# A change to a kernel

A Trainium2 kernel in raw Bass. Each change is traced through the code before it is run; then its result is given, and at the end why.

## The inputs

From the reference program:

~~~python
kernel_name = 'mk_cond_resid_d2_seqx_r4_488e15'
~~~

The reference program's inputs, by name, type and shape:

~~~text
x: float32 [4, 512, 256]
cond_1024: float32 [4, 256]
L0_cond_base_up: float32 [256, 256]
L0_cond_base_down: float32 [256, 256]
L0_cond_ln_gamma: float32 [256]
L0_cond_ln_beta: float32 [256]
L0_cond_W1: float32 [256, 256]
L0_cond_bias1: float32 [256]
L0_cond_W2: float32 [256, 8192]
L0_cond_bias2: float32 [8192]
L1_cond_Wx: float32 [256, 256]
L1_cond_Wh: float32 [256, 256]
L1_cond_b: float32 [256]
~~~

## The kernel

This version passes the check below. Parts that the changes do not touch are left out, as marked.

~~~python
from contextlib import ExitStack
import concourse.bass as bass
from concourse import mybir
F32 = mybir.dt.float32
BF16 = mybir.dt.bfloat16
ALU = mybir.AluOpType
ACT = mybir.ActivationFunctionType
AX = mybir.AxisListType
P = 128
RANK = 8
LN_EPS = 1e-5
TS = 16
PAIR = 2 * TS
NPART = 3
def adaptive_lowrank_then_recurrence(nc, x, cond, base_up, base_down, ln_gamma, ln_beta, W1, bias1, W2,
                                     bias2, Wx, Wh, b_rnn, out):
    B, T, D = x.shape
    K2 = D // P
    NTYPE = 4
    A1, B1, A2, B2 = range(NTYPE)
    Q = B * RANK
    WCOL = D * RANK
    CH = 512
    NCH = WCOL // CH
    NTT = T // P
    NTILE = T // TS
    NPAIR = NTILE // 2
# ... lines 28 to 33 stand in the diff
        def sb(name, shape, dt=F32):
            return ctx.enter_context(nc.sbuf_tensor(name, shape, dt))
        def sem(name):
            return ctx.enter_context(nc.semaphore(name))
        bank = [ctx.enter_context(nc.psum_tensor(f"bank{i}", [P, 512], F32)) for i in range(8)]
        cond_sb = sb("cond_sb", [B, D])
        gamma_sb = sb("gamma_sb", [B, D])
        beta_sb = sb("beta_sb", [B, D])
        w1_sb = sb("w1_sb", [P, K2, D])
        bias1_sb = sb("bias1_sb", [P, K2])
        bias2_sb = sb("bias2_sb", [NTYPE, WCOL])
        w2_sb = sb("w2_sb", [P, K2, NTYPE, WCOL])
        x_sb = sb("x_sb", [P, B, NTT, D])
        up_sb = sb("up_sb", [P, K2, D])
        down_sb = sb("down_sb", [P, K2, D])
        wx_sb = sb("wx_sb", [P, K2, D])
        wh_sb = sb("wh_sb", [P, K2, D])
        b_rows = sb("b_rows", [NPART, D])
        zeros = sb("zeros", [P, P])
        ident = sb("ident", [P, P])
        sel3 = sb("sel3", [P, P // RANK, RANK])
        rmask = sb("rmask", [P, RANK])
        bmask = sb("bmask", [P, B])
        quadrant = sb("quadrant", [NTYPE, NTYPE, Q])
# ... lines 58 to 62 left out
        cn = sb("cn", [B, D])
        eps_sb = sb("eps_sb", [B, 1])
        cT = sb("cT", [P, K2, B])
        gT = sb("gT", [P, K2, B])
# ... lines 67 to 72 stand in the diff
        upT = sb("upT", [P, K2, D])
# ... lines 74 to 80 stand in the diff
        wres = sb("wres", [P, 2, K2, D])
        b_part = sb("b_part", [NPART, 2, D], BF16)
        b_res = sb("b_res", [NPART, 2, D])
        b3 = sb("b3", [NPART, NPART, D])
# ... lines 85 to 92 stand in the diff
        y_sb = sb("y_sb", [P, K2, B, PAIR])
        o_sb = sb("o_sb", [P, D])
        h_hi = h_ring.bitcast(BF16).rearrange("p k s (b w) -> p k s b w", w=2)[:, :, :, :, 1]
        h_start_hi = h_start[:].bitcast(BF16).rearrange("p k (b w) -> p k b w", w=2)[:, :, :, 1]
        r_hi = r_ring[:].bitcast(BF16).rearrange("p k s (b w) -> p k s b w", w=2)[:, :, :, :, 1]
        ld_cond = sem("ld_cond")
# ... lines 99 to 105 stand in the diff
        ld_b = sem("ld_b")
        ld_rnn = sem("ld_rnn")
        const_ready = sem("const_ready")
        pool_step = sem("pool_step")
        dve_step = sem("dve_step")
        quadrant_ready = sem("quadrant_ready")
        var_ready = sem("var_ready")
        std_ready = sem("std_ready")
        cn_ready = sem("cn_ready")
        condT_ready = sem("condT_ready")
# ... lines 116 to 122 stand in the diff
        tr_moved = sem("tr_moved")
# ... lines 124 to 142 stand in the diff
        pad_ready = sem("pad_ready")
        xp1_ready = sem("xp1_ready")
        xr_ready = sem("xr_ready")
        xp2_ready = sem("xp2_ready")
        xp3_ready = sem("xp3_ready")
        h_ready = sem("h_ready")
# ... lines 149 to 151 left out
        y_ready = sem("y_ready")
        yT_ready = sem("yT_ready")
        o_ready = sem("o_ready")
# ... lines 155 to 168 stand in the diff
            return h_start[:, k] if pair == 0 and s == 0 else h_ring[:, k, slot(pair, s - 1)]
# ... lines 170 to 200 stand in the diff
                    sp.dma_start(out[b, bass.ds(done_pair * PAIR, PAIR), :],
                                 o_sb[PAIR * b:PAIR * (b + 1), :]).then_inc(out_done, 16)
            def output(pair, first, last):
                if not first:
                    write_pair(pair - 1)
                if last:
                    write_pair(pair)
            over_pairs(output)
            sp.wait_ge(out_done, 16 * B * NPAIR)
        @block.gpsimd
        def _(pool):
            nc.gpsimd.memset(zeros[:], 0.0).then_inc(pool_step, 1)
            nc.gpsimd.memset(ones[:], 1.0).then_inc(const_ready, 1)
            nc.gpsimd.memset(b3h[:], 0.0).then_inc(pool_step, 1)
            nc.gpsimd.memset(eps_sb[:], LN_EPS).then_inc(const_ready, 1)
            pool.wait_ge(pool_step, 2)
# ... lines 217 to 223 left out
            nc.gpsimd.tensor_copy(quadrant[:], ident[0:NTYPE, 0:NTYPE].unsqueeze(2).broadcast_to(
                [NTYPE, NTYPE, Q])).then_inc(quadrant_ready, 1)
            count = [2]
            def then_wait(ins):
                count[0] += 1
                ins.then_inc(pool_step, 1)
                pool.wait_ge(pool_step, count[0])
            def parts(src, dst):
                then_wait(nc.gpsimd.tensor_copy(dst[0][:], src[:]))
                then_wait(nc.gpsimd.tensor_tensor(wres[:, 0], src[:], dst[0][:], ALU.subtract))
                then_wait(nc.gpsimd.tensor_copy(dst[1][:], wres[:, 0]))
                then_wait(nc.gpsimd.tensor_tensor(wres[:, 1], wres[:, 0], dst[1][:], ALU.subtract))
                return nc.gpsimd.tensor_copy(dst[2][:], wres[:, 1])
            nc.gpsimd.memset(h_start[:, :, B:W], 0.0).then_inc(pad_ready, 1)
            nc.gpsimd.memset(r_ring[:, :, :, B:W], 0.0).then_inc(pad_ready, 1)
            nc.gpsimd.memset(l_ring[:, :, :, B:W], 0.0).then_inc(pad_ready, 1)
            pool.wait_ge(ld_b, 16)
            then_wait(nc.gpsimd.tensor_copy(b_part[:, 0], b_rows[:]))
            then_wait(nc.gpsimd.tensor_tensor(b_res[:, 0], b_rows[:], b_part[:, 0], ALU.subtract))
            then_wait(nc.gpsimd.tensor_copy(b_part[:, 1], b_res[:, 0]))
            then_wait(nc.gpsimd.tensor_tensor(b_res[:, 1], b_res[:, 0], b_part[:, 1], ALU.subtract))
            row = ident[0:NPART, 0:NPART]
            then_wait(nc.gpsimd.tensor_scalar(b3[:, 0], b_part[:, 0], row[:, 0:1], None, ALU.mult))
            then_wait(nc.gpsimd.tensor_scalar(b3[:, 1], b_part[:, 1], row[:, 1:2], None, ALU.mult))
            then_wait(nc.gpsimd.tensor_scalar(b3[:, 2], b_res[:, 1], row[:, 2:3], None, ALU.mult))
            then_wait(nc.gpsimd.tensor_tensor(b3[:, 0], b3[:, 0], b3[:, 1], ALU.add))
            nc.gpsimd.tensor_tensor(b3h[0:NPART], b3[:, 0], b3[:, 2], ALU.add).then_inc(bp_ready, 1)
            pool.wait_ge(ld_rnn, 32)
# ... lines 252 to 302 stand in the diff
            def move_rows(done_pair):
                act.wait_ge(yT_ready, K2 * (done_pair + 1))
# ... lines 305 to 325 stand in the diff
        @block.vector
        def _(dve):
            steps = [0]
            def then_wait(ins):
                steps[0] += 1
                ins.then_inc(dve_step, 1)
                dve.wait_ge(dve_step, steps[0])
            dve.wait_ge(ld_cond, 16)
            then_wait(nc.vector.bn_stats(stats[:], cond_sb[:]))
            nc.vector.bn_aggr(mv[:], stats[:]).then_inc(var_ready, 1)
            dve.wait_ge(std_ready, 1)
            then_wait(nc.vector.reciprocal(rstd[:], std[:]))
            then_wait(nc.vector.tensor_scalar(cn[:], cond_sb[:], mv[:, 0:1], rstd[:], ALU.subtract, ALU.mult))
            dve.wait_ge(ld_gb, 32)
            then_wait(nc.vector.tensor_tensor(cn[:], cn[:], gamma_sb[:], ALU.mult))
            nc.vector.tensor_tensor(cn[:], cn[:], beta_sb[:], ALU.add).then_inc(cn_ready, 1)
            dve.wait_ge(const_ready, 4)
            nc.vector.tensor_reduce(rmask[:], sel3[:].rearrange("p q r -> p r q"), AX.X, ALU.add)
            then_wait(nc.vector.tensor_reduce(bmask[:], sel3[:].rearrange("p (j b) r -> p b j r", b=B), AX.XY,
                                              ALU.add))
            dve.wait_ge(cT_psum, 1)
            nc.vector.tensor_copy(cT[:].rearrange("p k b -> p (k b)"),
                                  bank[7][:, 16:16 + K2 * B]).then_inc(cT_ready, 1)
            dve.wait_ge(g_ready, 2)
            nc.vector.tensor_copy(gRep[:], gT[:].unsqueeze(3).broadcast_to([P, K2, B, RANK])).then_inc(grep_ready, 1)
            DC = CH // RANK
            def keep_rank(h, c):
                rows = slice(Q * min(HALVES[h]), Q * min(HALVES[h]) + 2 * Q)
                dve.wait_ge(w_ready[h], c + 1)
                tmp = wmul[rows, c % 2].rearrange("p (d r) -> p d r", r=RANK)
# ... lines 356 to 394 stand in the diff
                                        ALU.subtract).then_inc(xr_ready, 1)
# ... lines 396 to 402 stand in the diff
            def output_sum(p, col0, in_pair):
                if p == 0 and not (isinstance(in_pair, int) and in_pair == 0):
                    dve.wait_ge(yT_ready, K2 * in_pair)
                for k in range(K2):
                    last = nc.vector.tensor_tensor(
                        y_sb[:, k, :, TS * p:TS * (p + 1)],
# ... lines 409 to 417 stand in the diff
                                                state_hi_before(pair, s, k)[:, 0:B],
                                                ALU.subtract).then_inc(r_ready, 1)
                    for k in range(K2):
                        dve.wait_ge(r_ready, 2 * PAIR * pair + 2 * s + k + 1)
# ... lines 422 to 469 stand in the diff
                    for j in HALVES[h]:
                        last = nc.tensor.matmul(bank[c][Q * j:Q * (j + 1), :],
                                                gRep[:, k].rearrange("p b r -> p (b r)"),
# ... lines 473 to 556 stand in the diff
                if halves[0] == 0 and pairs[0] == (0, 0):
                    nc.tensor.matmul(zb, b3h[:, P * m:P * (m + 1)], ones[:], start=True, stop=False,
                                     skip_group_check=True)
                for k in halves:
                    for w, v in pairs:
                        rhs = xp[v][:, k].rearrange("p (t q b) -> p t q b", q=2, b=B)[:, :, q, :]
                        nc.tensor.matmul(zb, wxp[w][:, k, P * m:P * (m + 1)], rhs, start=False, stop=False,
                                         skip_group_check=True)
            def output_transpose(done_pair, n):
                if n == 0:
                    pe.wait_ge(y_ready, 2 * done_pair + 2)
                    if not (isinstance(done_pair, int) and done_pair == 0):
# ... lines 569 to 577 stand in the diff
                        n = B if stop else W
                        return nc.tensor.matmul(zbank(p, q, m)[:, col0:col0 + n], whp[part][:, k, P * m:P * (m + 1)],
                                                rhs[:, 0:n],
                                                start=False, stop=stop, skip_group_check=True)
                    for k in range(K2):
                        pe.wait_ge(h_ready, done + k + 1)
                        for m in range(K2):
                            for part in range(NPART):
                                product(part, k, m, state_hi_before(pair, s, k))
                    pe.wait_ge(r_ready, done + 1)
# ... lines 588 to 590 left out
                    pe.wait_ge(r_ready, done + 2)
                    for part in range(2):
                        product(part, 1, 0, r_hi[:, 1, q, :])
                    pe.wait_ge(l_ready, done + 1)
                    product(0, 0, 0, l_ring[:, 0, q, :])
                    pe.wait_ge(l_ready, done + 2)
                    product(0, 1, 0, l_ring[:, 1, q, :], stop=True).then_inc(z_ready, 1)
                    for part in range(2):
                        product(part, 1, 1, r_hi[:, 1, q, :])
                    product(0, 0, 1, l_ring[:, 0, q, :])
# ... lines 601 to 614 stand in the diff
            pe.wait_ge(wxp_ready, 1)
            pe.wait_ge(bp_ready, 1)
            for arrived, pairs in ((xp1_ready, PAIRS6[0:3]), (xp2_ready, PAIRS6[3:5]), (xp3_ready, PAIRS6[5:6])):
                pe.wait_ge(arrived, 1)
                for q in range(2):
                    for m in range(K2):
                        input_products(0, q, m, range(K2), pairs)
# ... lines 622 to 642 left out
~~~

## The check

Each version is built for the chip and then run in the instruction-level simulator with its race detector on. The run must end, and the outputs must be finite and agree with the reference within bounds. A version can fail by a data race, a semaphore race, a deadlock, NaN or inf, wrong values, a read of memory that it has not written, or a refusal by the build. The simulator fills memory that was never written with NaN and refuses most reads of bytes that still belong to an earlier tile.

## Change 1, to the kernel above

~~~diff
--- before.py
+++ after.py
@@ -28,6 +28,8 @@
     RING = 2 * PAIR
     TC = TS * B
     W = 52
+    HQ = P // 2
+    WARM = 16
     assert B * PAIR == P
     assert Q == 32 and K2 == 2 and D == 256 and T == 512 and NCH == 4
     with ExitStack() as ctx:
@@ -67,6 +69,8 @@
         gRep = sb("gRep", [P, K2, B, RANK])
         wmul = sb("wmul", [P, 2, CH])
         fac = sb("fac", [P, D])
+        a2T = sb("a2T", [P, K2, Q])
+        b1T = sb("b1T", [P, K2, Q])
         facm = sb("facm", [P, B, D])
         b1m = sb("b1m", [Q, B, D])
         b2s = sb("b2s", [P, D])
@@ -74,7 +78,10 @@
         wd = sb("wd", [P, B, K2, D])
         wu = sb("wu", [P, B, K2, D])
         xT = sb("xT", [P, K2, B, T])
-        midT = x_sb[:].rearrange("p b n d -> p b (n d)").rearrange("p b (k t) -> p b k t", k=K2)
+        u_sb = sb("u_sb", [P, B, P])
+        v_sb = sb("v_sb", [Q, 2, B, HQ])
+        mid0 = sb("mid0", [P, K2, B, P])
+        mid_fill = sb("mid_fill", [P, K2, P])
         x2T = sb("x2T", [P, K2, T * B])
         whp = [sb(f"whp{i}", [P, K2, D], BF16) for i in range(NPART)]
         wxp = [sb(f"wxp{i}", [P, K2, D], BF16) for i in range(NPART)]
@@ -85,8 +92,8 @@
         b3h = sb("b3h", [P, D], BF16)
         xp = [sb(f"xp{i}", [P, K2, TC], BF16) for i in range(NPART)]
         x_res = sb("x_res", [P, K2, TC])
-        h_ring = w2_sb[:, 0].rearrange("p j n -> p (j n)")[:, 0:K2 * RING * W].rearrange(
-            "p (k s w) -> p k s w", k=K2, w=W)
+        h_ring = w2_sb[:, :, A2:].rearrange("p k j n -> p k (j n)")[:, :, 0:RING * W].rearrange(
+            "p k (s w) -> p k s w", w=W)
         h_start = sb("h_start", [P, K2, W])
         r_ring = sb("r_ring", [P, K2, 2, W])
         l_ring = sb("l_ring", [P, K2, 2, W], BF16)
@@ -99,7 +106,7 @@
         ld_gb = sem("ld_gb")
         ld_w1 = sem("ld_w1")
         ld_bias2 = sem("ld_bias2")
-        ld_x = [sem(f"ld_x{b}") for b in range(B)]
+        ld_x = [sem(f"ld_x{n}") for n in range(NTT)]
         ld_down = sem("ld_down")
         ld_up = sem("ld_up")
         ld_w2 = [[[sem(f"ld_w2_{h}_{c}_{k}") for k in range(K2)] for c in range(NCH)] for h in range(2)]
@@ -116,7 +123,6 @@
         cT_psum = sem("cT_psum")
         cT_ready = sem("cT_ready")
         hpre_ready = sem("hpre_ready")
-        h0_ready = sem("h0_ready")
         g_ready = sem("g_ready")
         grep_ready = sem("grep_ready")
         tr_ready = sem("tr_ready")
@@ -124,19 +130,30 @@
         upT_psum = sem("upT_psum")
         upT_ready = sem("upT_ready")
         w_ready = [sem(f"w_ready{h}") for h in range(2)]
-        a2_ready = sem("a2_ready")
-        b1_ready = sem("b1_ready")
-        b2_ready = sem("b2_ready")
-        wd_psum = sem("wd_psum")
-        wd_ready = sem("wd_ready")
-        wu_psum = sem("wu_psum")
-        wu_ready = sem("wu_ready")
+        fac_ready = [sem(f"fac_ready{h}") for h in range(2)]
+        a2T_psum = sem("a2T_psum")
+        a2T_ready = sem("a2T_ready")
+        b1T_psum = sem("b1T_psum")
+        b1T_ready = sem("b1T_ready")
+        u_psum = sem("u_psum")
+        u_ready = sem("u_ready")
+        v_psum = sem("v_psum")
+        v_ready = sem("v_ready")
         mid_psum = sem("mid_psum")
         mid_ready = sem("mid_ready")
         up_psum = sem("up_psum")
-        x2_ready = sem("x2_ready")
         x2_first = sem("x2_first")
         x2_rest = sem("x2_rest")
+        a2m_ready = sem("a2m_ready")
+        b1m_ready = sem("b1m_ready")
+        low_psum = sem("low_psum")
+        low_moved = sem("low_moved")
+        rows_psum = sem("rows_psum")
+        rows_moved = sem("rows_moved")
+        fmid_psum = sem("fmid_psum")
+        fmid_ready = sem("fmid_ready")
+        fup_psum = sem("fup_psum")
+        x2_fill = sem("x2_fill")
         whp_ready = sem("whp_ready")
         wxp_ready = sem("wxp_ready")
         bp_ready = sem("bp_ready")
@@ -155,14 +172,6 @@
         out_done = sem("out_done")
         block = ctx.enter_context(nc.Block())
         HALVES = ((A2, B2), (A1, B1))
-        def tr_bank(g):
-            return bank[4 + g % 2]
-        def low_bank(b):
-            return bank[6 + b % 2]
-        def mid_bank(b, m):
-            return bank[4 + 2 * (b % 2) + m]
-        def up_bank(b, n):
-            return bank[2 * b + n]
         def slot(pair, s):
             return (PAIR * pair + s) % RING
         def state_before(pair, s, k):
@@ -170,31 +179,45 @@
         def state_hi_before(pair, s, k):
             return h_start_hi[:, k] if pair == 0 and s == 0 else h_hi[:, k, slot(pair, s - 1)]
         SUMS, TURN, ROWS, PREFETCH = 3, 4, 5, 8
-        FIRST, PIECES, PIECE0 = 64, 2, 3
+        LOW, UNIT, ROWS_STEP = 1, 3, 12
+        NUNIT = B * (NTT - 1)
+        REST = {2: 2, 4: 5, 6: 6}
+        def unit_of(tile):
+            return 1 + (tile - UNIT) // B, (tile - UNIT) % B
+        def is_unit(tile):
+            return UNIT <= tile < UNIT + NUNIT
         def zbank(p, q, m):
             return bank[4 * p + 2 * q + m]
+        def low_out(tile, s):
+            return bank[4 * (1 - tile % 2) + 1 + s % 3][:, P:P + D]
+        def fmid_out(tile, m):
+            return bank[4 * (1 - tile % 2) + 1 + m][:, P:2 * P]
+        def fup_out(tile, n):
+            return bank[4 * (1 - tile % 2) + 3][:, P * (1 + n):P * (2 + n)]
+        def rows_out(tile):
+            return bank[4 * (1 - tile % 2) + 1][:, 2 * P:4 * P]
         def over_pairs(body):
             for pair in range(NPAIR):
                 body(pair, pair == 0, pair == NPAIR - 1)
         @block.sync
         def _(sp):
             w2v = W2.rearrange("(k p) (j n) -> k p j n", p=P, j=NTYPE)
-            def load_x(b):
-                sp.dma_start(x_sb[:, b], x[b].rearrange("(n p) d -> p n d", p=P)).then_inc(ld_x[b], 16)
+            def load_x(n):
+                sp.dma_start(x_sb[:, :, n], x[:, P * n:P * (n + 1)].rearrange("b p d -> p b d")).then_inc(ld_x[n], 16)
             def load_w2(h):
                 j = min(HALVES[h])
                 for c in range(NCH):
                     for k in range(K2):
                         sp.dma_start(w2_sb[:, k, j:j + 2, CH * c:CH * (c + 1)],
                                      w2v[k, :, j:j + 2, CH * c:CH * (c + 1)]).then_inc(ld_w2[h][c][k], 16)
+            load_x(0)
+            sp.dma_start(down_sb[:], base_down.rearrange("(k p) n -> p k n", p=P)).then_inc(ld_down, 16)
             load_w2(0)
-            load_x(1)
-            sp.dma_start(down_sb[:], base_down.rearrange("(k p) n -> p k n", p=P)).then_inc(ld_down, 16)
-            load_x(2)
-            load_x(3)
-            load_w2(1)
             sp.dma_start(wx_sb[:], Wx.rearrange("(k p) n -> p k n", p=P)).then_inc(ld_rnn, 16)
             sp.dma_start(wh_sb[:], Wh.rearrange("(k p) n -> p k n", p=P)).then_inc(ld_rnn, 16)
+            load_w2(1)
+            for n in range(1, NTT):
+                load_x(n)
             def write_pair(done_pair):
                 sp.wait_ge(o_ready, done_pair + 1)
                 for b in range(B):
@@ -252,51 +275,49 @@
             parts(wx_sb, wxp).then_inc(wxp_ready, 1)
             pool.wait_ge(wxp_ready, 1)
             parts(wh_sb, whp).then_inc(whp_ready, 1)
-            for h in range(2):
-                pool.wait_ge(w_ready[h], NCH)
+            pool.wait_ge(w_ready[0], NCH)
             nc.gpsimd.memset(h_ring[:, :, :, B:W], 0.0).then_inc(pad_ready, 1)
         @block.scalar
         def _(act):
             act.dma_start(cond_sb[:], cond).then_inc(ld_cond, 16)
+            act.dma_start(bias2_sb[:], bias2.rearrange("(j n) -> j n", j=NTYPE)).then_inc(ld_bias2, 16)
+            act.dma_start(w1_sb[:], W1.rearrange("(k p) n -> p k n", p=P)).then_inc(ld_w1, 16)
             act.dma_start(gamma_sb[:], ln_gamma.partition_broadcast(B)).then_inc(ld_gb, 16)
             act.dma_start(beta_sb[:], ln_beta.partition_broadcast(B)).then_inc(ld_gb, 16)
-            act.dma_start(bias2_sb[:], bias2.rearrange("(j n) -> j n", j=NTYPE)).then_inc(ld_bias2, 16)
-            act.dma_start(w1_sb[:], W1.rearrange("(k p) n -> p k n", p=P)).then_inc(ld_w1, 16)
             act.dma_start(bias1_sb[:], bias1.rearrange("(k p) -> p k", p=P),
                           allow_slow_non_contiguous=True).then_inc(ld_w1, 16)
-            act.dma_start(b_rows[:], b_rnn.partition_broadcast(NPART)).then_inc(ld_b, 16)
-            act.dma_start(x_sb[:, 0], x[0].rearrange("(n p) d -> p n d", p=P)).then_inc(ld_x[0], 16)
-            act.dma_start(up_sb[:], base_up.rearrange("(k p) n -> p k n", p=P)).then_inc(ld_up, 16)
             act.wait_ge(const_ready, 4)
             act.wait_ge(var_ready, 1)
             nc.scalar.activation(std[:], mv[:, 1:2], ACT.Sqrt, bias=eps_sb[:]).then_inc(std_ready, 1)
+            act.dma_start(up_sb[:], base_up.rearrange("(k p) n -> p k n", p=P)).then_inc(ld_up, 16)
+            act.dma_start(b_rows[:], b_rnn.partition_broadcast(NPART)).then_inc(ld_b, 16)
             act.wait_ge(condT_ready, 1)
             for m in range(K2):
                 nc.scalar.copy(h_start[:, m, 0:B], bank[7][:, B * m:B * (m + 1)]).then_inc(h_ready, 1)
-            def move_transposes(g):
-                act.wait_ge(tr_ready, g + 1)
-                nc.scalar.copy(xT[:, g % K2, g // K2, :], tr_bank(g)[:]).then_inc(tr_moved, 1)
+            for k in range(K2):
+                act.wait_ge(tr_ready, k + 1)
+                nc.scalar.copy(xT[:, k, :, 0:P], bank[6 - k][:].rearrange("p (b t) -> p b t", b=B)).then_inc(
+                    tr_moved, 1)
             act.wait_ge(hpre_ready, 1)
             act.wait_ge(ld_w1, 32)
             for m in range(K2):
                 nc.scalar.activation(gT[:, m, :], bank[7][:, 32 + B * m:32 + B * (m + 1)], ACT.Gelu,
                                      bias=bias1_sb[:, m:m + 1]).then_inc(g_ready, 1)
-            move_transposes(0)
-            move_transposes(1)
             act.wait_ge(upT_psum, 1)
             nc.scalar.copy(upT[:].rearrange("p k n -> p (k n)"), bank[6][:]).then_inc(upT_ready, 1)
-            for g in range(K2, B * K2):
-                move_transposes(g)
-            for b in range(B):
-                for m in range(K2):
-                    act.wait_ge(mid_psum, K2 * b + m + 1)
-                    nc.scalar.activation(midT[:, b, m, :], mid_bank(b, m)[:], ACT.Gelu).then_inc(mid_ready, 1)
+            act.wait_ge(a2T_psum, 1)
+            nc.scalar.copy(a2T[:].rearrange("p k q -> p (k q)"), bank[7][:, 64:64 + K2 * Q]).then_inc(a2T_ready, 1)
+            for m in range(K2):
+                act.wait_ge(mid_psum, m + 1)
+                nc.scalar.activation(mid0[:, m].rearrange("p b t -> p (b t)"), bank[4 + m][:], ACT.Gelu).then_inc(
+                    mid_ready, 1)
+            act.wait_ge(b1T_psum, 1)
+            nc.scalar.copy(b1T[:].rearrange("p k q -> p (k q)"), bank[7][:, 128:128 + K2 * Q]).then_inc(b1T_ready, 1)
             def x_part1(col0):
                 nc.scalar.copy(xp[0][:], x2T[:, :, bass.ds(col0, TC)]).then_inc(xp1_ready, 1)
             def x_part2(tile_no):
                 act.wait_ge(xr_ready, tile_no + 1)
                 nc.scalar.copy(xp[1][:], x_res[:]).then_inc(xp2_ready, 1)
-            act.wait_ge(x2_ready, K2 * (B - 1))
             act.wait_ge(x2_first, K2)
             x_part1(0)
             x_part2(0)
@@ -305,21 +326,38 @@
                 if not (isinstance(done_pair, int) and done_pair == 0):
                     act.wait_ge(out_done, 16 * B * done_pair)
                 nc.scalar.copy(o_sb[:], zbank(1, 0, 0)[:, D:2 * D]).then_inc(o_ready, 1)
+            def fill_mid(tile, m):
+                act.wait_ge(fmid_psum, K2 * (tile - UNIT) + m + 1)
+                nc.scalar.activation(mid_fill[:, m], fmid_out(tile, m), ACT.Gelu).then_inc(fmid_ready, 1)
+            def fill_rows(tile):
+                n, b = unit_of(tile + 1)
+                act.wait_ge(rows_psum, tile + 1 - UNIT + 1)
+                nc.scalar.copy(xT[:, :, b, P * n:P * (n + 1)],
+                               rows_out(tile).rearrange("p (k t) -> p k t", k=K2)).then_inc(rows_moved, 1)
             def states(pair, first, last):
                 for s in range(PAIR):
+                    tile, i = 2 * pair + s // TS, s % TS
                     for m in range(K2):
                         act.wait_ge(z_ready, 2 * PAIR * pair + 2 * s + m + 1)
                         zt = zbank(s // TS, s % 2, m)[:, B * (s % TS // 2):B * (s % TS // 2 + 1)]
                         nc.scalar.activation(h_ring[:, m, slot(pair, s), 0:B], zt, ACT.Tanh).then_inc(h_ready, 1)
                     if not (last and s >= TS):
-                        if s % TS == 0:
-                            if 2 * pair + s // TS > 2:
-                                act.wait_ge(y_ready, 2 * pair + s // TS - 2)
+                        if i == 0:
+                            if tile + 1 in REST:
+                                act.wait_ge(x2_rest, REST[tile + 1])
+                            if (tile + 1) % (P // TS) == 0:
+                                act.wait_ge(x2_fill, B * K2 * ((tile + 1) // (P // TS)))
+                            if tile > 2:
+                                act.wait_ge(y_ready, tile - 2)
                             x_part1((PAIR * pair + TS * (s // TS + 1)) * B)
-                        if s % TS == 1:
-                            x_part2(2 * pair + s // TS + 1)
+                        if i == 1:
+                            x_part2(tile + 1)
                     if s == ROWS and not first:
                         move_rows(pair - 1)
+                    if is_unit(tile) and i in (2, 3):
+                        fill_mid(tile, i - 2)
+                    if is_unit(tile + 1) and i == ROWS_STEP:
+                        fill_rows(tile)
                 if last:
                     move_rows(pair)
             over_pairs(states)
@@ -356,39 +394,31 @@
                 then_wait(nc.vector.tensor_tensor(
                     tmp, bank[c][rows, :].rearrange("p (d r) -> p d r", r=RANK),
                     rmask[rows].unsqueeze(1).broadcast_to([2 * Q, DC, RANK]), ALU.mult))
-                then_wait(nc.vector.tensor_reduce(fac[rows, DC * c:DC * (c + 1)], tmp, AX.X, ALU.add))
+                nc.vector.tensor_reduce(fac[rows, DC * c:DC * (c + 1)], tmp, AX.X, ALU.add).then_inc(fac_ready[h], 1)
+                dve.wait_ge(fac_ready[h], c + 1)
             for c in range(NCH):
                 keep_rank(0, c)
-            nc.vector.tensor_copy(b2s[Q * A2:Q * (A2 + 1)], fac[Q * B2:Q * (B2 + 1)]).then_inc(b2_ready, 1)
-            for b in range(B):
-                nc.vector.tensor_scalar(facm[Q * A2:Q * (A2 + 1), b], fac[Q * A2:Q * (A2 + 1)],
-                                        bmask[Q * A2:Q * (A2 + 1), b:b + 1], None, ALU.mult).then_inc(a2_ready, 1)
-            dve.wait_ge(ld_down, 16)
-            for b in range(B):
-                dve.wait_ge(wd_psum, b + 1)
-                nc.vector.tensor_tensor(wd[:, b].rearrange("p k n -> p (k n)"), low_bank(b)[:],
-                                        down_sb[:].rearrange("p k n -> p (k n)"), ALU.add).then_inc(wd_ready, 1)
-            for c in range(NCH):
+            keep_rank(1, 0)
+            dve.wait_ge(u_psum, 1)
+            rows = slice(Q * B2, Q * (B2 + 1))
+            nc.vector.tensor_tensor(u_sb[rows], bank[6][rows, :].rearrange("p (b t) -> p b t", b=B),
+                                    bmask[rows].unsqueeze(2).broadcast_to([Q, B, P]), ALU.mult).then_inc(u_ready, 1)
+            for c in range(1, NCH):
                 keep_rank(1, c)
-            for b in range(B):
-                nc.vector.tensor_scalar(b1m[:, b], fac[Q * B1:Q * (B1 + 1)], bmask[Q * B1:Q * (B1 + 1), b:b + 1],
-                                        None, ALU.mult).then_inc(b1_ready, 1)
-            dve.wait_ge(upT_ready, 1)
-            for b in range(B):
-                dve.wait_ge(wu_psum, b + 1)
-                nc.vector.tensor_tensor(wu[:, b].rearrange("p k n -> p (k n)"), bank[b][:],
-                                        upT[:].rearrange("p k n -> p (k n)"), ALU.add).then_inc(wu_ready, 1)
-            def make_x2(b, n, t0, t1):
+            def mask_v(h):
+                dve.wait_ge(v_psum, h + 1)
+                nc.vector.tensor_tensor(v_sb[:, h],
+                                        bank[6][0:Q, B * HQ * h:B * HQ * (h + 1)].rearrange("p (b t) -> p b t", b=B),
+                                        bmask[0:Q].unsqueeze(2).broadcast_to([Q, B, HQ]), ALU.mult).then_inc(
+                                            v_ready, 1)
+            def make_x2(n, t0, t1):
                 return nc.vector.scalar_tensor_tensor(
-                    out=x2T[:, n].rearrange("p (t b) -> p b t", b=B)[:, b, t0:t1], in0=xT[:, n, b, t0:t1], scalar=2.0,
-                    in1=up_bank(b, n)[:, t0:t1], op0=ALU.mult, op1=ALU.add)
-            for b in range(B):
-                for n in range(K2):
-                    dve.wait_ge(up_psum, K2 * b + n + 1)
-                    if b < B - 1:
-                        make_x2(b, n, 0, T).then_inc(x2_ready, 1)
-                    else:
-                        make_x2(b, n, 0, FIRST).then_inc(x2_first, 1)
+                    out=x2T[:, n].rearrange("p (t b) -> p b t", b=B)[:, :, t0:t1], in0=xT[:, n, :, t0:t1], scalar=2.0,
+                    in1=bank[4 + n][:].rearrange("p (b t) -> p b t", b=B)[:, :, t0:t1], op0=ALU.mult, op1=ALU.add)
+            mask_v(0)
+            for n in range(K2):
+                dve.wait_ge(up_psum, n + 1)
+                make_x2(n, 0, PAIR).then_inc(x2_first, 1)
             def x_res1(tile_no, col0):
                 dve.wait_ge(xp1_ready, tile_no + 1)
                 nc.vector.tensor_tensor(x_res[:], x2T[:, :, bass.ds(col0, TC)], xp[0][:],
@@ -396,7 +426,6 @@
             def x_part3(tile_no):
                 dve.wait_ge(xp2_ready, tile_no + 1)
                 nc.vector.tensor_tensor(xp[2][:], x_res[:], xp[1][:], ALU.subtract).then_inc(xp3_ready, 1)
-            dve.wait_ge(x2_ready, K2 * (B - 1))
             dve.wait_ge(x2_first, K2)
             x_res1(0, 0)
             x_part3(0)
@@ -409,9 +438,42 @@
                         x2T[:, k, bass.ds(col0, TC)].rearrange("p (t b) -> p b t", b=B),
                         h_ring[:, k, slot(in_pair, TS * p):slot(in_pair, TS * p) + TS, 0:B].rearrange("p t b -> p b t"), ALU.add)
                 last.then_inc(y_ready, 1)
+            def rest_of_first_quarter(i):
+                if i in (0, 3):
+                    make_x2(i // 3, PAIR, 2 * PAIR).then_inc(x2_rest, 1)
+                if i == 4:
+                    mask_v(1)
+                if 5 <= i < 9:
+                    n, quarter = (i - 5) // 2, 2 + (i - 5) % 2
+                    dve.wait_ge(up_psum, K2 + n + 1)
+                    make_x2(n, PAIR * quarter, PAIR * (quarter + 1)).then_inc(x2_rest, 1)
+                if i == 11:
+                    nc.vector.tensor_copy(b2s[Q * A2:Q * (A2 + 1)], fac[Q * B2:Q * (B2 + 1)]).then_inc(a2m_ready, 1)
+                if i >= 12:
+                    b = i - 12
+                    nc.vector.tensor_scalar(facm[Q * A2:Q * (A2 + 1), b], fac[Q * A2:Q * (A2 + 1)],
+                                            bmask[Q * A2:Q * (A2 + 1), b:b + 1], None, ALU.mult).then_inc(a2m_ready, 1)
+            def move_low(which, i):
+                j = i - 3
+                dve.wait_ge(low_psum, B * K2 * which + j + 1)
+                b, k = j // K2, j % K2
+                dst, base = (wd, down_sb) if which == 0 else (wu, upT)
+                nc.vector.tensor_tensor(dst[:, b, k], low_out(LOW + which, j), base[:, k], ALU.add).then_inc(
+                    low_moved, 1)
+            def mask_b1(b):
+                nc.vector.tensor_scalar(b1m[:, b], fac[Q * B1:Q * (B1 + 1)], bmask[Q * B1:Q * (B1 + 1), b:b + 1],
+                                        None, ALU.mult).then_inc(b1m_ready, 1)
+            def fill_x2(tile, n):
+                t, b = unit_of(tile)
+                dve.wait_ge(fup_psum, K2 * (tile - UNIT) + n + 1)
+                nc.vector.scalar_tensor_tensor(
+                    out=x2T[:, n].rearrange("p (t b) -> p b t", b=B)[:, b, P * t:P * (t + 1)],
+                    in0=xT[:, n, b, P * t:P * (t + 1)], scalar=2.0, in1=fup_out(tile, n), op0=ALU.mult,
+                    op1=ALU.add).then_inc(x2_fill, 1)
             def residues(pair, first, last):
                 for s in range(PAIR):
                     q = s % 2
+                    tile, i = 2 * pair + s // TS, s % TS
                     for k in range(K2):
                         dve.wait_ge(h_ready, 2 * PAIR * pair + 2 * s + k + 1)
                         nc.vector.tensor_tensor(r_ring[:, k, q, 0:B], state_before(pair, s, k)[:, 0:B],
@@ -422,48 +484,52 @@
                         nc.vector.tensor_tensor(l_ring[:, k, q, 0:B], r_ring[:, k, q, 0:B], r_hi[:, k, q, 0:B],
                                                 ALU.subtract).then_inc(l_ready, 1)
                     if not (last and s >= TS):
-                        if s % TS == 1:
-                            x_res1(2 * pair + s // TS + 1, (PAIR * pair + TS * (s // TS + 1)) * B)
-                        if s % TS == 2:
-                            x_part3(2 * pair + s // TS + 1)
-                    if first and PIECE0 <= s < PIECE0 + PIECES * K2:
-                        n, i = (s - PIECE0) % K2, (s - PIECE0) // K2
-                        make_x2(B - 1, n, FIRST + (T - FIRST) // PIECES * i,
-                                FIRST + (T - FIRST) // PIECES * (i + 1)).then_inc(x2_rest, 1)
+                        if i == 1:
+                            x_res1(tile + 1, (PAIR * pair + TS * (s // TS + 1)) * B)
+                        if i == 2:
+                            x_part3(tile + 1)
                     if s == SUMS and not first:
                         output_sum(1, (PAIR * pair - TS) * B, pair - 1)
                     if s == TS + SUMS:
                         output_sum(0, PAIR * pair * B, pair)
+                    if tile == 0:
+                        rest_of_first_quarter(i)
+                    if tile in (LOW, LOW + 1) and 3 <= i < 11:
+                        move_low(tile - LOW, i)
+                    if tile == LOW and 11 <= i < 15:
+                        mask_b1(i - 11)
+                    if is_unit(tile) and i in (6, 8):
+                        fill_x2(tile, (i - 6) // 2)
                 if last:
                     dve.wait_ge(h_ready, 2 * PAIR * (pair + 1) + 2)
                     output_sum(1, (PAIR * pair + TS) * B, pair)
             over_pairs(residues)
         @block.tensor
         def _(pe):
+            zeros_h = zeros[:].bitcast(BF16)
+            pe.wait_ge(pool_step, 1)
+            for _ in range(WARM):
+                nc.tensor.matmul(bank[0][:, 0:D], zeros_h[:, 0:P], zeros_h[:, 0:D], start=True, stop=True)
             pe.wait_ge(const_ready, 4)
             pe.wait_ge(ld_cond, 16)
             for k in range(K2):
                 last = nc.tensor.transpose(bank[7][:, B * k:B * (k + 1)], cond_sb[:, P * k:P * (k + 1)],
                                            ident[0:B, 0:B])
             last.then_inc(condT_ready, 1)
-            pe.wait_ge(ld_bias2, 16)
-            pe.wait_ge(quadrant_ready, 1)
-            for c in range(NCH):
+            def bias_product(c):
                 nc.tensor.matmul(bank[c][:], quadrant[:].rearrange("j i q -> j (i q)"),
                                  bias2_sb[:, CH * c:CH * (c + 1)], start=True, stop=False, skip_group_check=True)
-            pe.wait_ge(cn_ready, 1)
-            pe.wait_ge(h_ready, 2)
-            for k in range(K2):
-                last = nc.tensor.transpose(bank[7][:, 16 + B * k:16 + B * (k + 1)], cn[:, P * k:P * (k + 1)],
-                                           ident[0:B, 0:B])
-            last.then_inc(cT_psum, 1)
-            pe.wait_ge(ld_w1, 32)
-            pe.wait_ge(cT_ready, 1)
-            for m in range(K2):
-                for k in range(K2):
-                    last = nc.tensor.matmul(bank[7][:, 32 + B * m:32 + B * (m + 1)], w1_sb[:, k, P * m:P * (m + 1)],
-                                            cT[:, k, :], start=(k == 0), stop=(k == K2 - 1))
-            last.then_inc(hpre_ready, 1)
+            def columns(ps, b=B):
+                return ps.rearrange("p (b t) -> p b t", b=b)
+            def first_transposes(k):
+                for b in range(B):
+                    last = nc.tensor.transpose(bank[6 - k][:, P * b:P * (b + 1)], x_sb[:, b, 0, P * k:P * (k + 1)],
+                                               ident[:])
+                last.then_inc(tr_ready, 1)
+            def base_down_product(m, k):
+                pe.wait_ge(tr_moved, k + 1)
+                nc.tensor.matmul(columns(bank[4 + m][:]), down_sb[:, k, P * m:P * (m + 1)], xT[:, k, :, 0:P],
+                                 start=(k == 0), stop=False, skip_group_check=True)
             def w_products(h, c):
                 for k in range(K2):
                     pe.wait_ge(ld_w2[h][c][k], 16)
@@ -473,84 +539,90 @@
                                                 w2_sb[:, k, j, CH * c:CH * (c + 1)], start=False,
                                                 stop=(k == K2 - 1), skip_group_check=True)
                 last.then_inc(w_ready[h], 1)
-            def transposes(g):
-                if g % K2 == 0:
-                    pe.wait_ge(ld_x[g // K2], 16)
-                if g >= 2:
-                    pe.wait_ge(tr_moved, g - 1)
-                for i in range(NTT):
-                    last = nc.tensor.transpose(tr_bank(g)[:, P * i:P * (i + 1)],
-                                               x_sb[:, g // K2, i, P * (g % K2):P * (g % K2 + 1)], ident[:])
-                last.then_inc(tr_ready, 1)
-            def up_transposes():
-                pe.wait_ge(ld_up, 16)
-                for i in range(K2 * K2):
-                    last = nc.tensor.transpose(bank[6][:, P * i:P * (i + 1)],
-                                               up_sb[:, i % K2, P * (i // K2):P * (i // K2 + 1)], ident[:])
-                last.then_inc(upT_psum, 1)
-            def low_down(b):
-                pe.wait_ge(a2_ready, b + 1)
-                if b >= 2:
-                    pe.wait_ge(wd_ready, b - 1)
+            def factor_transposes(j, h, col0, done):
                 for k in range(K2):
-                    last = nc.tensor.matmul(low_bank(b)[:, D * k:D * (k + 1)],
-                                            facm[Q * A2:Q * (A2 + 1), b, P * k:P * (k + 1)],
-                                            b2s[Q * A2:Q * (A2 + 1), :], start=True, stop=True)
-                last.then_inc(wd_psum, 1)
-            def low_up(b):
-                pe.wait_ge(b1_ready, b + 1)
+                    pe.wait_ge(fac_ready[h], NCH // K2 * (k + 1))
+                    last = nc.tensor.transpose(bank[7][:, col0 + Q * k:col0 + Q * (k + 1)],
+                                               fac[Q * j:Q * (j + 1), P * k:P * (k + 1)],
+                                               ident[Q * j:Q * (j + 1), Q * j:Q * (j + 1)])
+                last.then_inc(done, 1)
+            def base_up_product(n, k):
+                nc.tensor.matmul(bank[4 + n][:], upT[:, k, P * n:P * (n + 1)],
+                                 mid0[:, k].rearrange("p b t -> p (b t)"), start=(k == 0), stop=False,
+                                 skip_group_check=True)
+            def v_product(h, k):
+                last = nc.tensor.matmul(columns(bank[6][0:Q, B * HQ * h:B * HQ * (h + 1)]), b1T[:, k],
+                                        mid0[:, k, :, HQ * h:HQ * (h + 1)], start=(k == 0), stop=(k == K2 - 1))
+                if k == K2 - 1:
+                    last.then_inc(v_psum, 1)
+            def a1_product(h, n):
+                pe.wait_ge(v_ready, h + 1)
+                nc.tensor.matmul(columns(bank[4 + n][:])[:, :, HQ * h:HQ * (h + 1)], fac[Q * A1:Q * (A1 + 1), P * n:P * (n + 1)],
+                                 v_sb[:, h], start=False, stop=(h == 1), skip_group_check=True).then_inc(up_psum, 1)
+            pe.wait_ge(ld_x[0], 16)
+            first_transposes(0)
+            first_transposes(1)
+            pe.wait_ge(ld_bias2, 16)
+            pe.wait_ge(quadrant_ready, 1)
+            bias_product(0)
+            pe.wait_ge(cn_ready, 1)
+            pe.wait_ge(h_ready, 2)
+            for k in range(K2):
+                last = nc.tensor.transpose(bank[7][:, 16 + B * k:16 + B * (k + 1)], cn[:, P * k:P * (k + 1)],
+                                           ident[0:B, 0:B])
+            last.then_inc(cT_psum, 1)
+            pe.wait_ge(ld_down, 16)
+            base_down_product(0, 0)
+            pe.wait_ge(ld_w1, 32)
+            pe.wait_ge(cT_ready, 1)
+            for m in range(K2):
                 for k in range(K2):
-                    last = nc.tensor.matmul(bank[b][:, D * k:D * (k + 1)], b1m[:, b, P * k:P * (k + 1)],
-                                            fac[Q * A1:Q * (A1 + 1), :], start=True, stop=True)
-                last.then_inc(wu_psum, 1)
-            def down(b):
-                pe.wait_ge(wd_ready, B if b else 1)
-                if b >= 2:
-                    pe.wait_ge(mid_ready, K2 * (b - 1))
-                for m in range(K2):
-                    for k in range(K2):
-                        last = nc.tensor.matmul(mid_bank(b, m)[:], wd[:, b, k, P * m:P * (m + 1)],
-                                                xT[:, k, b, :], start=(k == 0), stop=(k == K2 - 1))
-                    last.then_inc(mid_psum, 1)
-            def up(b):
-                pe.wait_ge(wu_ready, 2 if b == 0 else B)
-                pe.wait_ge(mid_ready, K2 * (b + 1))
-                for n in range(K2):
-                    for k in range(K2):
-                        last = nc.tensor.matmul(up_bank(b, n)[:], wu[:, b, k, P * n:P * (n + 1)],
-                                                midT[:, b, k, :], start=(k == 0), stop=(k == K2 - 1))
-                    last.then_inc(up_psum, 1)
+                    last = nc.tensor.matmul(bank[7][:, 32 + B * m:32 + B * (m + 1)], w1_sb[:, k, P * m:P * (m + 1)],
+                                            cT[:, k, :], start=(k == 0), stop=(k == K2 - 1))
+            last.then_inc(hpre_ready, 1)
+            bias_product(1)
+            base_down_product(0, 1)
+            bias_product(2)
             pe.wait_ge(grep_ready, 1)
             w_products(0, 0)
-            transposes(0)
+            base_down_product(1, 0)
             w_products(0, 1)
-            transposes(1)
+            bias_product(3)
+            base_down_product(1, 1)
             w_products(0, 2)
-            up_transposes()
+            pe.wait_ge(ld_up, 16)
+            for i in range(K2 * K2):
+                last = nc.tensor.transpose(bank[6][:, P * i:P * (i + 1)],
+                                           up_sb[:, i % K2, P * (i // K2):P * (i // K2 + 1)], ident[:])
+            last.then_inc(upT_psum, 1)
             w_products(0, 3)
-            for g in range(K2, 3 * K2):
-                transposes(g)
-            pe.wait_ge(b2_ready, 1)
+            w_products(1, 0)
+            factor_transposes(A2, 0, 64, a2T_psum)
             pe.wait_ge(upT_ready, 1)
-            low_down(0)
-            low_down(1)
-            transposes(6)
-            transposes(7)
-            low_down(2)
-            low_down(3)
-            pe.wait_ge(tr_moved, B * K2)
-            down(0)
-            w_products(1, 0)
-            down(1)
+            pe.wait_ge(a2T_ready, 1)
+            for k in range(K2):
+                last = nc.tensor.matmul(columns(bank[6][Q * B2:Q * (B2 + 1), :]), a2T[:, k], xT[:, k, :, 0:P],
+                                        start=(k == 0), stop=(k == K2 - 1))
+            last.then_inc(u_psum, 1)
             w_products(1, 1)
+            pe.wait_ge(u_ready, 1)
+            for m in range(K2):
+                nc.tensor.matmul(columns(bank[4 + m][:]), fac[Q * B2:Q * (B2 + 1), P * m:P * (m + 1)],
+                                 u_sb[Q * B2:Q * (B2 + 1)], start=False, stop=True, skip_group_check=True).then_inc(
+                                     mid_psum, 1)
             w_products(1, 2)
+            pe.wait_ge(mid_ready, K2)
+            for k in range(K2):
+                base_up_product(0, k)
             w_products(1, 3)
-            down(2)
-            for b in range(B):
-                low_up(b)
-            down(3)
-            for b in range(B):
-                up(b)
+            for k in range(K2):
+                base_up_product(1, k)
+            factor_transposes(B1, 1, 128, b1T_psum)
+            pe.wait_ge(b1T_ready, 1)
+            for k in range(K2):
+                v_product(0, k)
+            for n in range(K2):
+                a1_product(0, n)
             PAIRS6 = [(0, 0), (1, 0), (2, 0), (0, 1), (1, 1), (0, 2)]
             def input_products(p, q, m, halves, pairs=PAIRS6):
                 zb = zbank(p, q, m)[:, 0:TC // 2]
@@ -569,9 +641,56 @@
                         pe.wait_ge(o_ready, done_pair)
                 nc.tensor.transpose(zbank(1, 0, 0)[:, D + P * n:D + P * (n + 1)],
                                     y_sb[:, n].rearrange("p b t -> p (b t)"), ident[:]).then_inc(yT_ready, 1)
+            def rest_of_first_quarter(i):
+                if i in (0, 1):
+                    v_product(1, i)
+                if i in (4, 5):
+                    a1_product(1, i - 4)
+            def low_product(which, i):
+                b, k = i // K2, i % K2
+                if which == 0:
+                    pe.wait_ge(a2m_ready, b + 2)
+                    left, right = facm[Q * A2:Q * (A2 + 1), b], b2s[Q * A2:Q * (A2 + 1), :]
+                else:
+                    pe.wait_ge(b1m_ready, b + 1)
+                    left, right = b1m[:, b], fac[Q * A1:Q * (A1 + 1), :]
+                if i >= 3:
+                    pe.wait_ge(low_moved, B * K2 * which + i - 2)
+                nc.tensor.matmul(low_out(LOW + which, i), left[:, P * k:P * (k + 1)], right, start=True,
+                                 stop=True).then_inc(low_psum, 1)
+            def unit_product(tile, i):
+                t, b = unit_of(tile)
+                u, n, k = tile - UNIT, i // 2 % K2, i % K2
+                if i == 0:
+                    pe.wait_ge(rows_moved, u + 1)
+                if i == 2 and u > 0:
+                    pe.wait_ge(x2_fill, K2 * u)
+                if i == 4:
+                    pe.wait_ge(fmid_ready, K2 * (u + 1))
+                if i < 4:
+                    ins = nc.tensor.matmul(fmid_out(tile, n), wd[:, b, k, P * n:P * (n + 1)],
+                                           xT[:, k, b, P * t:P * (t + 1)], start=(k == 0), stop=(k == K2 - 1))
+                    if k == K2 - 1:
+                        ins.then_inc(fmid_psum, 1)
+                else:
+                    ins = nc.tensor.matmul(fup_out(tile, n), wu[:, b, k, P * n:P * (n + 1)], mid_fill[:, k],
+                                           start=(k == 0), stop=(k == K2 - 1))
+                    if k == K2 - 1:
+                        ins.then_inc(fup_psum, 1)
+            def turn_rows(tile):
+                n, b = unit_of(tile + 1)
+                if b == 0:
+                    pe.wait_ge(ld_x[n], 16)
+                if tile + 1 == UNIT:
+                    pe.wait_ge(low_moved, 2 * B * K2)
+                for k in range(K2):
+                    last = nc.tensor.transpose(rows_out(tile)[:, P * k:P * (k + 1)], x_sb[:, b, n, P * k:P * (k + 1)],
+                                               ident[:])
+                last.then_inc(rows_psum, 1)
             def recurrence(pair, first, last):
                 for s in range(PAIR):
                     p, q = s // TS, s % 2
+                    tile, i = 2 * pair + p, s % TS
                     col0 = B * (s % TS // 2)
                     done = 2 * PAIR * pair + 2 * s
                     def product(part, k, m, rhs, stop=False):
@@ -601,14 +720,26 @@
                     product(0, 1, 1, l_ring[:, 1, q, :], stop=True).then_inc(z_ready, 1)
                     if TURN <= s < TURN + K2 and not first:
                         output_transpose(pair - 1, s - TURN)
-                    i = s % TS - PREFETCH
-                    if i >= 0 and not (last and p == 1):
-                        if i == 0:
-                            pe.wait_ge(xp2_ready, 2 * pair + p + 2)
-                            pe.wait_ge(xp3_ready, 2 * pair + p + 2)
+                    if tile == 0:
+                        rest_of_first_quarter(i)
+                    if tile in (LOW, LOW + 1) and i < PREFETCH:
+                        low_product(tile - LOW, i)
+                    if is_unit(tile) and i < PREFETCH:
+                        unit_product(tile, i)
+                    if is_unit(tile + 1) and i == ROWS_STEP:
+                        turn_rows(tile)
+                    if i >= PREFETCH and not (last and p == 1):
+                        if i == PREFETCH:
+                            pe.wait_ge(xp3_ready, tile + 2)
                             if p == 0 and not first:
                                 pe.wait_ge(o_ready, pair)
-                        input_products(1 - p, i // 4, i // 2 % 2, [i % 2])
+                            if tile == 0:
+                                pe.wait_ge(x2_rest, 4)
+                        e = i - PREFETCH
+                        if i < ROWS_STEP or i > ROWS_STEP + 1:
+                            input_products(1 - p, e // 4, e // 2 % 2, [e % 2])
+                        if i == ROWS_STEP + 1:
+                            input_products(1 - p, 1, 0, range(K2))
                 if last:
                     for n in range(K2):
                         output_transpose(pair, n)
~~~

### Trace

1. Diff in order.
   - Constants HQ=64, WARM=16.
   - New SBUF a2T, b1T, u_sb, v_sb, mid0, mid_fill. midT is removed, and h_ring moves to the j=2,3 part of w2_sb.
   - ld_x is now per time quarter. There are new semaphores fac_ready, a2T/b1T, u/v, low, rows, fmid, fup, x2_fill. The bank helpers change to low_out, fmid_out, fup_out, rows_out.
   - SP and ACT loads are reordered. The Pool pad memset waits only for w_ready[0].
   - ACT: quarter 0 moves early, and the fills move into the recurrence. DVE: factored products u and v, then x2 pieces, low moves and fills.
   - PE: warm matmuls, first-quarter factored path, then low_product, unit_product, turn_rows, and a changed prefetch order.

2. h_ring bytes. j=2,3 gives 4096 floats per k, and RING*W = 64*52 = 3328, so it fits. `load_w2(1)` writes j=0,1 only. The pad memset waits `w_ready[0]` = 4, after the last PE read of j=2,3. ACT writes state only after z_ready, which PE raises later than those matmuls, and matmuls complete in order. The overlap is closed.

3. Does any early bank get written while read? Bank 7: condT is read before h_ready 2, cn before cT_ready, hpre before grep_ready, a2T before a2T_ready, b1T before b1T_ready, and PE waits on each. Bank 6: the xT transpose is moved (tr_moved 1), upT is moved (upT_ready), u is read (u_ready), then v. Banks 4 and 5: bank 5 holds first_transposes(1), and base_down_product(1,0) comes after base_down_product(0,1), which waited tr_moved 2. mid_ready 2 precedes base_up_product(0,0). These all close.

4. Banks 0..3: `w_products(1, 0)` now follows w_products(0,3) with no wait for keep_rank(0,0). It writes partitions 0..63 of bank 0, while DVE may read 64..127. The Trainium skill's PSUM page measures different quadrants of one bank as clean, and the bytes are disjoint. A small risk remains only if the detector works by whole bank.

5. Operands at partition 96: `fac[Q * B2:...]` and `u_sb[Q * B2:...]` both start at 96, and the array accepts starts 0/32/64/96 for operands of 32 partitions like these. The u output at 96..127 is one column tile. Both are legal by that rule.

6. First quarter, remaining half. v_product(1) runs at i=0,1 into bank 6 columns 256..511, after v_ready 1. DVE reads banks 4 and 5 at i=0 and 3, then does mask_v(1) at i=4. PE a1_product(1,0) waits v_ready 2. x2_rest reaches 3,4 (bank 4) at i=5,6 and 5,6 (bank 5) at i=7,8. PE at i=8 waits 4, then starts bank 4. Bank 5 is started at i=10, after PE has waited for step 10's l_ready, which DVE raises behind its i=8 work on a strict FIFO. Closed.

7. Counts. a2m_ready totals 1+4=5 and low_product needs b+2 ≤ 5. b1m_ready needs ≤ 4. low_moved totals 16, and turn_rows(2) waits 2*4*2=16. In move_low, j=7 is moved at i=10. Units are tiles 3..14. x2_fill reaches 8 at the end of tile 6, and ACT in tile 7 waits 8. Quarter 2 comes from tiles 7..10, so 16 precedes the wait in tile 15. Quarter 3 is done by tile 14, before tile 24. REST: tile 2 needs 2, tile 4 needs 5, tile 6 needs 6, matching the order of increments. No cycle appears.

8. Prefetch coverage. i=8,9 → (q0,m0). i=10,11 → (q0,m1). i=12 skips. i=13 → (q1,m0) both halves. i=14,15 → (q1,m1). Every bank gets its bias matmul with start=True and all six part pairs for both halves.

9. Written bits. Every input_products bank starts with `start=True`, and later products have start=False. Between the prefetch and the next tile's products, does anything clear those bits? low_product, unit_product and output_transpose use the other tile's banks only at i<8, before the bank's bias start, so they are harmless. turn_rows is different: it runs at `i == ROWS_STEP` = 12.

10. Tile 2: `rows_out` is `bank[4 * (1 - tile % 2) + 1]` = bank 5, columns 256..511. Bank 5 is zbank(1,0,1), and its input sums in columns 0..31 were written at i=10 and 11. The transposes at i=12 touch other columns but the same bank and all four quadrants. At tile 3 step 0, `product(...)` adds to columns 0..3 with start=False.

11. Do the fp32 transposes carry first_mm? Their flag is not printed. The earlier tr_bank(g) code reuses one bank for successive transposes with nothing between them to clear bits, and it gave right values. That fits transposes that start their own group. The PSUM page says a first_mm write clears the bits of the whole 2 KiB bank over the quadrants written, and lists packed transposes with flags 0x1. If so, bits of columns 0..31 are cleared at i=12.

12. Consequence: in tile 3 the first start=False matmul on columns 0..3 overwrites instead of adding, and the Wx input and bias for output half m=1 at even steps vanish. Columns 4..7, up to 28..31, suffer the same at later even steps. The next bank start for bank 5 comes in tile 4, too late. For tile 3 turn_rows writes bank 1 and damages tile 4, and so on for turn_rows at tiles 2..13, i.e. damage to tiles 3..14. tanh keeps everything finite, but h lacks its input term, which is far beyond rounding.

13. ACT's read of rows: fill_rows at i=12 precedes the tanh of step 13, whose h_ready PE waits for before step 14. PE's next use of bank 5 is tile 3, so no collision arises. The rows_psum wait is tile-1: 1 for tile 2, 12 for tile 13. Closed.

14. Weighing: waits, counts and byte ranges close. The quadrant-disjoint overlap in bank 0 is a minor race risk. The strongest fault is the transpose into a bank that already holds an open sum, met on every schedule if the transpose starts a group. The forecast is finite wrong values; the doubt lies in the unprinted transpose flag.

Verdict before the run: it gives wrong values (chance of passing: 27 in 100).

### Result

The version failed with a data race.

~~~text
PsumBankConflict: PSUM bank conflict (core 0): PE WRITE(bank3) and the earlier DVE READ(bank3) both use PSUM bank 3, partitions 0-31, and nothing orders them: the earlier instruction is DVE instruction #299 and engine PE is only synchronized with DVE instructions through #298.
Prior Instruction I-3139 : DVE TensorScalarPtr wait:S[fup_psum]>=1 out=[dt.float32@x2T_set+512:[[4096, 128], [4, 128]]] in=[dt.float32@xT_set+128:[[4096, 128], [1, 128]], 2, dt.float32@bank3_set+128:[[512, 128], [1, 128]]] op0=AluOpType.mult reverse0=False op1=AluOpType.add reverse1=False apply_transpose=False is_tensor_scalar_addr=False is_scalar_tensor_tensor=True is_tensor_tensor_scan=False negate_second_output=False  update:S[x2_fill]++1
Current Instruction I-9094 :  PE Matmult out=[dt.float32@bank3_set+256:[[512, 128], [1, 128]]] in=[dt.float32@mid_fill_set:[[256, 128], [1, 128]], dt.float32@wu_set+128:[[2048, 128], [1, 128]]] start_tensor_calc=True stop_tensor_calc=False tile_size=(128, 128) tile_position=(0, 0) 
~~~

## Trying a fix

In tile 3 `fup_out` puts both outputs in bank 3: n=0 at columns 128..255, n=1 at 256..383. DVE #299 (I-3139) reads n=0 after `fup_psum` reaches 1. PE's I-9094 begins n=1 at i=6. PE has then waited only for step 6's `l_ready`, raised before `fill_x2(tile, 0)`, hence sync through #298. The new `fup_out` set this off. A repair can separate the banks or add a wait. Bank +2 is free: ACT read it before `fmid_ready`, and its next sum starts at i=13. This keeps the pipeline without another wait. A related printed slip, steps 10 to 12: `rows_out` transposes into bank +1 at i=12, over its open sum, likely clearing written bits. Bank +3 starts only at i=14.

~~~diff
--- before.py
+++ after.py
@@ -194,7 +194,7 @@
             return bank[4 * (1 - tile % 2) + 1 + m][:, P:2 * P]
         def fup_out(tile, n):
-            return bank[4 * (1 - tile % 2) + 3][:, P * (1 + n):P * (2 + n)]
+            return bank[4 * (1 - tile % 2) + 3 - n][:, P * (1 + n):P * (2 + n)]
         def rows_out(tile):
-            return bank[4 * (1 - tile % 2) + 1][:, 2 * P:4 * P]
+            return bank[4 * (1 - tile % 2) + 3][:, 2 * P:4 * P]
         def over_pairs(body):
             for pair in range(NPAIR):
~~~

DVE reads n=0 from bank +3 while PE writes n=1 to bank +2. DVE's read at i=8 precedes the `l_ready` that PE needs before i=13. Rows enter bank +3 at i=12, and ACT moves them before the step 13 `h_ready` that gates PE's start at i=14. No count or space total changes. Remaining doubt is a later race or numerical fault that the first stop concealed, but the printed orders close. Chance of passing: 83 in 100.

The patched version passed the check.

The run confirms the bank split for `fup_out`. It does not prove the `rows_out` hunk, which no run tested alone, and the patched version was not run on a chip. The split cures the race with no added wait. "PE has then waited only for step 6's `l_ready`" is false: it also waited for `h_ready`, `r_ready` and, at i=4, `fmid_ready`, and none of these orders the read.

## Why change 1 failed

Two engines need an order for one bank and quadrant even at disjoint columns. The Trainium skill's PSUM page measures a hardware error and wrong read data when such accesses overlap, so a chip is exposed to harm. Before the change, `up_bank(b, n)` returned `bank[2 * b + n]`, a bank of its own for each output, so no later up product reached a bank that DVE was still reading.

The trace in hindsight. No step tested the pair inside one unit. Step 9 said `low_product, unit_product and output_transpose use the other tile's banks only at i<8` and called them harmless, looking only at written bits. Step 14 then declared that waits, counts and byte ranges close; for the waits that is false, since none orders DVE's read of n=0 before PE's write of n=1.

Evaluating `fup_out` for n=0 and n=1, and setting DVE's `i in (6, 8)` beside PE's i=6, shows the overlap. The neighbours hint at it: `low_out` rotates over three banks with a low_moved wait, and `fmid_out` uses one bank per m.

Steps 10 to 12 found a real bank share: `rows_out(2)` is bank 5, where sums were opened at i=10. The first run stopped on the race, and the patched version moves the rows to base+3, so neither run shows whether those sums would have been lost. Step 11 inferred a clearing flag partly from buffer reuse, which does not prove the flag. Whether a chip clears those bits stays open, not run. Step 12 is also wrong about when columns 4 to 31 would suffer: each product without `stop` writes W = 52 columns, so with cleared bits the first product of tile 3 would already overwrite all of columns 0 to 31.

To carry over. When a change packs several matmul outputs into one PSUM bank, compare each engine's read of one output with PE's write of the next by bank and quadrant, step by step, and find the wait between them even where the columns are disjoint.
